# A change to a kernel

A Trainium2 kernel in raw Bass. Each change is traced through the code before it is run; then its result is given, and at the end why.

## The kernel

This version passes the check below. Parts that the changes do not touch are left out, as marked.

~~~python
import math
from contextlib import ExitStack
import numpy as np
import concourse.bass as bass
from concourse import mybir
from concourse.alu_op_type import AluOpType as ALU
F32 = mybir.dt.float32
F32R = mybir.dt.float32r
I32 = mybir.dt.int32
ACT = mybir.ActivationFunctionType
AX = mybir.AxisListType
P = 128
RANGE, LOWEST = 40.0, -28.0
TWO_PI = 6.283185
class Signal:
    def __init__(self, sem, items, by=1):
        self.sem, self.by = sem, by
        self.order = list(items)
        self.value = {item: by * (i + 1) for i, item in enumerate(self.order)}
        self.made = 0
    def of(self, item):
        assert self.order[self.made] == item, (self.sem, self.order[self.made], item)
        self.made += 1
        return self.sem, self.by
    def at(self, item):
        return self.sem, self.value[item]
class Queue:
    def __init__(self, engine):
        self.engine, self.passed = engine, {}
    def wait_ge(self, sem, value):
        if self.passed.get(sem, 0) < value:
            self.engine.wait_ge(sem, value)
            self.passed[sem] = value
class Banks:
    def __init__(self, n, uses):
        self.at = {}
        for i, (use, _) in enumerate(uses):
            self.at[use] = (i % n, uses[i - n][1] if i >= n else None)
def macaron(nc, x, small, gate_w, sw1, sw2, b2_rows, w_experts, w_mem, w_q, w_bd, w_out, out):
    B, T, D = x.shape
    KC = D // P
    E = gate_w.shape[2]
    SH = sw1.shape[2]
    SC = SH // P
    EC = 2
    H = EC * P
    WE = KC * H + EC * D
    K, HH, M, KQ, CW, NV = 32, 8, 8, 4, 4, 24
    ND = K - 4
    KH = K * HH
    HALVES = KH // P
    TB = T // P
    VT = K * NV // P
    KT = P // HH
    QUARTERS = 2 * HALVES
    VH = VT // HALVES
    KPQ = K // KQ
    QH = KQ // HALVES
    STEPS = HALVES * M
# ... lines 60 to 72 left out
    NBS = [(2 * gt * P + E * (P - 1)) // P for gt in GTS]
    NB = max(NBS)
    assert all(JOBS[qs[0]][1] // GB == JOBS[qs[-1]][1] // GB and JOBS[qs[0]][0] == JOBS[qs[-1]][0] for qs in GROUPS)
    ctx = ExitStack()
    with ctx:
        def sb(name, shape, dt=F32):
            return ctx.enter_context(nc.sbuf_tensor(name, shape, dt))
# ... lines 80 to 89 left out
        gT = bias_parts[:, 1, :]
# ... lines 91 to 108 left out
        norm_sb = small_sb[:, SC + 28:SC + 30]
        scale_sb = small_sb[K:2 * K, SC + 30:SC + 31]
        b1_sb = small_sb[:, SC + 32:SC + 32 + EC * E].rearrange("p (c e) -> p c e", c=EC)
        slope = sb("slope", [K, 8])
        turns_sb = sb("turns_sb", [P, KC * (KQ * P + KH + K)])
# ... lines 114 to 120 stand in the diff
        earlier = sb("earlier", [P, P])
        ones = sb("ones", [P, P])
        before = sb("before", [P, E, E])
        steps_of = sb("steps_of", [P, E])
        block_of = sb("block_of", [P, NB])
# ... lines 126 to 154 left out
        slots = sb("slots", [P, 2, NB, 2])
# ... lines 156 to 161 left out
        NK = 3
        kval = sb("kval", [P, NK, T])
        pwx = sb("pwx", [P, HALVES, T])
        outT = sb("outT", [P, HALVES, 2, T])
        NQX = 2
        qx = sb("qx", [P, NQX, 2, T])
# ... lines 168 to 175 left out
        tail_sb = sb("tail_sb", [P, (VT + 2) * T])
        yT = tail_sb[:, 0:VT * T].rearrange("p (v t) -> p v t", v=VT)
        sil = tail_sb[:, VT * T:(VT + 2) * T].rearrange("p (s t) -> p s t", s=2)
        scaled = sil
# ... lines 180 to 182 left out
        misc = ctx.enter_context(nc.psum_tensor("misc", [P, 2, T], F32))
        xps = ctx.enter_context(nc.psum_tensor("xps", [P, 2, T], F32))
# ... lines 185 to 209 left out
        def piece(engine, stage, cost, *after, bank=(), table=None):
            part = stage[-1] if len(stage) > 1 else 0
            if part and (engine, (*stage[:-1], part - 1)) in work:
                after = (*after, (engine, (*stage[:-1], part - 1)))
            work[engine, stage] = (cost, [(a[0], a[1], a[2] if len(a) > 2 else 0.0) for a in after], bank, table)
# ... lines 215 to 238 left out
        def plan_job(q):
            (f, b), g = JOBS[q], GROUP_OF[q]
            second = q != GROUPS[g][0]
            rows, turned_rows = rows_free(("fetch", q))
# ... lines 243 to 256 left out
            kept_rows = [("ACT", ("turn", q, tb)) for tb in range(TB)]
# ... lines 258 to 330 left out
        def plan_head(b):
            rows, turned_rows = rows_free(("a_load", b))
# ... lines 333 to 346 left out
            kept_rows = [("ACT", ("a_turn", b, tb)) for tb in range(TB)]
            before = []
            for i in (HALVES, *range(HALVES)):
                s = ("a_mem", b, i)
                free = [("DVE", ("c_turn", *divmod((HALVES * b + i - NK) * M + M - 1, STEPS)))] \
# ... lines 352 to 359 left out
            piece("DVE", ("a_fall", b), 4.0, ("ACT", ("a_p", b)))
            piece("DVE", ("a_den", b), 5.8, ("DVE", ("a_fall", b)))
            for q in range(KQ):
                s = ("a_q", b, q)
                piece("PE", s, 3.45, *kept_rows, weights, bank=[("misc", ("ACT", s))])
                piece("ACT", s, 0.48, ("PE", s))
                piece("SP", s, 0.5, ("ACT", s), *([("SP", ("c_query", b - 2, STEPS - 1), 3.5)] if b >= 2 else []))
            for half in range(HALVES):
                s = ("a_spread", b, half)
                piece("PE", s, 1.02, ("DVE", ("a_fall", b)),
                      *([("DVE", ("c_scan", b - 1, half * M + M - 1))] if b else []), bank=[("misc", ("ACT", s))])
                piece("ACT", s, 0.48, ("PE", s))
        def plan_step(i):
# ... lines 373 to 379 stand in the diff
                  *([("DVE", ("c_times", *STEPS_OF[i - 1]))] if i else []))
            piece("DVE", ("c_times", b, n), 2.27, ("DVE", ("c_scan", b, n)), ("SP", ("c_query", b, n), 4.5))
            piece("DVE", ("c_sum", b, n), 2.41 if m else 1.2, ("DVE", ("c_times", b, n)),
                  *([] if m or not b else [("PE", ("o_gate", b - 1, half * VH + VH - 1))]))
        def plan_tail(b):
            if b + 1 < B:
                piece("ACT", ("w_tail", b), 0.2, ("PE", ("a_q", b + 1, KQ - 1)), ("PE", ("a_mem", b + 1, 1)))
            rows_before_it = [("PE", ("o_rows", b - 1, TB - 1))] if b else []
            for half in range(HALVES):
                s = ("c_out", b, half)
                if half:
                    free = [("SP", ("c_out", b, 0), 2.4), ("DVE", ("o_mul", b, VH - 1))]
                else:
                    free = [("POOL", ("o_rows", b - 1, tb), 3.6) for tb in range(TB)] if b else []
# ... lines 394 to 406 stand in the diff
                s = ("o_rows", b, tb)
                piece("PE", s, 5.15, ("DVE", ("o_mul", b, VT - 1)), ("ACT", ("w_tail", min(b, B - 2)), 16.0),
                      bank=[("misc", ("ACT", s))])
                summed = []
                if b == B - 1:
                    piece("DVE", ("o_sum", b, tb), 1.5, ("PE", s), ("SP", ("fetch", NJ - 1), 3.6))
# ... lines 413 to 472 stand in the diff
                for engine, stage, time in after:
                    follow[engine, stage].append((k, time))
            done = [k for k in work if not missing[k]]
            count = dict(missing)
            for k in done:
                for n, _ in follow[k]:
                    count[n] -= 1
                    if count[n] == 0:
                        done.append(n)
            assert len(done) == len(work)
            way = {}
            for k in reversed(done):
                way[k] = work[k][0] + max((way[n] + time + HOP for n, time in follow[k]), default=0.0)
# ... lines 486 to 492 stand in the diff
            for k in work:
                made.setdefault(k[0], [])
                free[k[0]] = 0.0
                open_now.setdefault(k[0], [])
# ... lines 497 to 506 stand in the diff
                for engine, ks in open_now.items():
                    at = {k: earliest(k) for k in ks}
                    first = max(free[engine], min(at.values(), default=math.inf))
                    if first < math.inf:
                        choices.append((first, engine, max((k for k in ks if at[k] <= first), key=way.get)))
                at, engine, k = min(choices)
                cost, _, banks, needs = work[k]
                if engine == "ACT" and needs and needs != table:
                    cost, table = cost + 1.3, needs
                free[engine] = ended[k] = at + cost
                made[engine].append(k[1])
                open_now[engine].remove(k)
# ... lines 519 to 526 left out
        HOP = 0.2
# ... lines 528 to 540 left out
        def signal(name, items, by=1):
            return Signal(ctx.enter_context(nc.semaphore(name)), items, by)
# ... lines 543 to 546 left out
        BN = [(b, n) for b in range(B) for n in range(STEPS)]
        BHALF = [(b, half) for b in range(B) for half in range(HALVES)]
        BV = [(b, v) for b in range(B) for v in range(VT)]
# ... lines 550 to 566 left out
        y_made = signal("s_y", BV)
# ... lines 568 to 610 left out
        y_kept = signal("s_y_kept", BV)
        consts = signal("s_consts", range(14))
# ... lines 613 to 628 left out
        a_summed = [signal(f"s_a_summed{tb}", range(B), 16) for tb in range(TB)]
        rows_merged = [signal(f"s_rows_merged{b}", [b], 16) for b in range(B)]
        out_merged = [signal(f"s_out_merged{b}", [b], 16) for b in range(B)]
        small_loaded = signal("s_small_loaded", range(3), 16)
        b2_moved = signal("s_b2_moved", [0], 16)
        shared_loaded = [signal(f"s_shared{i}", [0], 16) for i in range(2)]
        bd_loaded = signal("s_bd_loaded", [0], 16)
        head_loaded = signal("s_head_loaded", [(b, i) for b in staged("w_head", "ACT") for i in range(2)], 16)
# ... lines 637 to 645 stand in the diff
            return [y_added[side].at((g, NBS[g] - 1 - (NBS[g] - 1 - side) % 2)) for side in range(2)]
        def rows_before(use, tb):
            i = TURNS.index(use)
            if i == 0:
                return []
            name, n = TURNS[i - 1]
            return [xn_stored[tb].at(n), turned.at((n, tb))] if name == "fetch" else [q_stored[tb].at(n)]
        def turned_before(use):
            i = TURNS.index(use)
# ... lines 655 to 658 left out
        misc_uses, xps_uses, hps_uses, yps_uses = [], [], [], []
        for s in ORDER:
# ... lines 661 to 676 left out
            elif s[0] == "acc":
                yps_uses.append((s, acc_kept.at(s[1:])))
            elif s[0] == "two":
                yps_uses.append((s, ys_kept.at(s[1:])))
            elif s[0] == "a_turn":
                misc_uses.append((s, an_made.at(s[1:])))
            elif s[0] == "a_mem":
                misc_uses.append((s, convolved.at((*s[1:], CW - 1))))
            elif s[0] == "a_q":
                misc_uses.append((s, qT_made.at(s[1:])))
            elif s[0] == "a_spread":
                misc_uses.append((s, pwx_made.at(s[1:])))
# ... lines 689 to 696 stand in the diff
        hps_turn, yps_turn = Banks(2, hps_uses), Banks(2, yps_uses)
        ctx.enter_context(nc.allow_non_contiguous_dma(reason="small vectors, loaded once"))
        def tensor_program():
            PE = nc.tensor
            pe = Queue(PE)
            def bank_of(turns, use):
                bank, ended = turns.at[use]
                if ended:
                    pe.wait_ge(*ended)
                return bank
            def turn_rows(q, tb):
                bank = bank_of(xps_turn, ("turn", q, tb))
# ... lines 709 to 720 left out
            def gate_logits(q):
                bank = bank_of(xps_turn, ("logits", q))
                pe.wait_ge(*consts.at(5))
# ... lines 724 to 728 left out
            def gate_columns_turn(q):
                bank = bank_of(xps_turn, ("gT", q))
                pe.wait_ge(*consts.at(5))
# ... lines 732 to 735 left out
            def hidden(q, n):
# ... lines 737 to 754 left out
            def count(g):
                bank = bank_of(xps_turn, ("place", g))
                pe.wait_ge(*consts.at(5))
# ... lines 758 to 768 left out
            def turn_block(g, j):
                bank = bank_of(xps_turn, ("x", g, j))
                pe.wait_ge(*placing.at((g, 12)))
                if j % AT_ONCE == 0:
                    js = range(j, min(j + AT_ONCE, NBS[g]))
                    _, places = nc.values_load_multi_w_load_instructions(
# ... lines 775 to 819 left out
            def query_input(b, q):
# ... lines 821 to 823 left out
                for c in range(KC):
                    t = PE.matmul(misc[:, bank, :], wq_sb[:, c, q * P:(q + 1) * P],
                                  xnT[:, c, :], start=c == 0, stop=c == KC - 1)
                t.then_inc(*q_made.of((b, q)))
            def spread_falls(b, half):
                bank = bank_of(misc_turn, ("a_spread", b, half))
                pe.wait_ge(*falling.at((b, 1)))
                PE.matmul(misc[:, bank, :], reps[b % 2][:, half * P:(half + 1) * P], pw[b % 2][:, 1, :],
                          start=True, stop=True).then_inc(*spread_p.of((b, half)))
            def spread_inverse(b, half):
                bank = bank_of(misc_turn, ("c_out", b, half))
# ... lines 835 to 850 stand in the diff
                pe.wait_ge(*y_kept.at((b, VT - 1)))
                for v in range(VT):
                    t = PE.matmul(misc[:, bank, :], yT[:, v, tb * P:(tb + 1) * P], wout_sb[:, v, :],
                                  start=v == 0, stop=v == VT - 1)
                t.then_inc(*rows_made.of((b, tb)))
            pe.wait_ge(*consts.at(1))
            for stage, *at in ORDER:
                if stage == "turn":
                    turn_rows(*at)
                elif stage == "chunks":
                    logit_chunks(*at)
                elif stage == "logits":
# ... lines 863 to 893 left out
        def scalar_program():
            SE = nc.scalar
            act = Queue(SE)
            def keep_x(q, tb):
# ... lines 898 to 901 left out
                SE.copy(xnT[:, :, tb * P:(tb + 1) * P],
                        xps[:, bank, :].rearrange("p (c t) -> p c t", c=KC)).then_inc(*x_kept.of((q, tb)))
            def keep_chunks(q):
# ... lines 905 to 907 left out
                SE.copy(chunks_sb[:, :], xps[:, xps_turn.at["chunks", q][0], :]).then_inc(*chunks_kept.of(q))
# ... lines 909 to 923 left out
            def keep_block(g, j):
# ... lines 925 to 930 left out
                SE.copy(xT[:, j % 2, :, :],
                        xps[:, bank, :].rearrange("p (c t) -> p c t", c=KC)).then_inc(*xT_kept.of((g, j)))
# ... lines 933 to 948 left out
            def keep_sums(g, j):
# ... lines 950 to 956 left out
                SE.activation(ys[:, j % 2, :], yps[:, bank, :], ACT.Copy,
                              scale=slots[:, g % 2, j, 1:2]).then_inc(*ys_kept.of((g, j)))
# ... lines 959 to 984 left out
            def keep_rows(b, tb):
# ... lines 986 to 990 left out
                else:
                    act.wait_ge(*y_kept.at((b, VT - 1)))
                SE.copy(out_row(tb), misc[:, misc_turn.at["o_rows", b, tb][0], :]).then_inc(*rows_kept.of((b, tb)))
            def keep_an(b, tb):
# ... lines 995 to 998 left out
                SE.copy(xnT[:, :, tb * P:(tb + 1) * P],
                        misc[:, bank, :].rearrange("p (c t) -> p c t", c=KC)).then_inc(*an_made.of((b, tb)))
            def keep_q(b, q):
                bank = misc_turn.at["a_q", b, q][0]
                act.wait_ge(*q_made.at((b, q)))
                SE.copy(xin[:, q, :], misc[:, bank, :]).then_inc(*qT_made.of((b, q)))
# ... lines 1005 to 1007 left out
            def keep_falls(b, half):
# ... lines 1009 to 1012 left out
                SE.copy(pwx[:, half, :], misc[:, bank, :]).then_inc(*pwx_made.of((b, half)))
            def waves(b, n):
                s = n % 2
                act.wait_ge(*consts.at(5))
                act.wait_ge(*phase_made.at((b, n)))
                SE.activation(trig[:, s, 0, :], trig[:, s, 1, :], ACT.Abs).then_inc(*abs_made.of((b, n)))
                act.wait_ge(*abs_made.at((b, n)))
                SE.activation(trig[:, s, 1, :], trig[:, s, 1, :], ACT.Sin, scale=TWO_PI)
                SE.activation(trig[:, s, 0, :], trig[:, s, 0, :], ACT.Sin, scale=-TWO_PI,
                              bias=half_pi[:, 0:1]).then_inc(*trig_made.of((b, n)))
# ... lines 1023 to 1029 stand in the diff
                    SE.activation(sil[:, v % 2, :], xps[:, gate, :], ACT.Silu).then_inc(*sil_made.of((b, v)))
                else:
                    SE.activation(sil[64:P, v % 2, :], misc[64:P, value, :], ACT.Silu)
                    SE.activation(sil[0:64, v % 2, :], xps[0:64, gate, :], ACT.Silu).then_inc(*sil_made.of((b, v)))
            def load_head_weights(b):
# ... lines 1035 to 1040 left out
            def load_tail_weights(b):
                act.wait_ge(*q_made.at((b + 1, KQ - 1)))
                act.wait_ge(*mem_made.at((b + 1, 1)))
                SE.dma_start(wout_sb, w_out).then_inc(*tail_loaded.of(b))
            for stage, *at in ORDERS["ACT"]:
# ... lines 1046 to 1085 left out
                elif stage == "w_soft":
                    act.wait_ge(*weighing.at(2))
                    act.wait_ge(*consts.at(5))
                    SE.activation(slope[:, 2:3], slope[:, 1:2], ACT.Exp).then_inc(*slope_exp.of(0))
        def vector_program():
            VE = nc.vector
            vec = Queue(VE)
            def sum_rows_in_place(b, tb):
# ... lines 1094 to 1098 left out
                VE.tensor_tensor(row, row, misc[:, misc_turn.at["o_rows", b, tb][0], :], ALU.add).then_inc(*o_summed.of(tb))
# ... lines 1100 to 1113 left out
            def rank_logits(q):
                bank = xps_turn.at["logits", q][0]
                ts = tiles_of(q)
                vec.wait_ge(*consts.at(5))
# ... lines 1118 to 1164 left out
            def keep_gT(q):
# ... lines 1166 to 1169 left out
                VE.tensor_copy(gT, xps[0:BR, bank, :]).then_inc(*gT_made.of(q))
            def place(g):
# ... lines 1172 to 1230 left out
            def tell_rows(g):
# ... lines 1232 to 1235 left out
                into, rows = into_i[:, g % 2, 0:NBS[g]], rows_i[:, g % 2, 0:NBS[g]]
                VE.tensor_copy(rows, slots[:, g % 2, 0:NBS[g], 0]).then_inc(*rows_told.of((g, 0)))
                vec.wait_ge(*rows_told.at((g, 0)))
                if INTO[g][1] is out_rows and not PAIR_OF[g]:
                    VE.tensor_scalar(into, rows, GR, T, ALU.is_ge, ALU.mult).then_inc(*rows_told.of((g, 1)))
                    vec.wait_ge(*rows_told.at((g, 1)))
                    VE.tensor_tensor(into, into, rows, ALU.add).then_inc(*rows_told.of((g, 2)))
# ... lines 1243 to 1254 left out
            def convolve(b, i):
# ... lines 1256 to 1259 left out
                if i < HALVES and HALVES * b + i >= NK:
                    vec.wait_ge(*phase_made.at(divmod((HALVES * b + i - NK) * M + M - 1, STEPS)))
# ... lines 1262 to 1266 left out
            def log_weights(b):
                p, most = pw[b % 2][:, 0, :], pw[b % 2][:, 1, :]
                none = zero1[b % 2 * 2 * K:(b % 2 * 2 + 1) * K, 0:1].broadcast_to([K, T])
                vec.wait_ge(*convolved.at((b, HALVES, CW - 1)))
                VE.tensor_scalar(s_row, s_row, scale_sb[:, 0:1], 20.0, ALU.mult, ALU.min).then_inc(*p_log.of((b, 0)))
                vec.wait_ge(*p_log.at((b, 0)))
                if b >= 2:
                    vec.wait_ge(*spread_den.at((b - 2, HALVES - 1)))
                VE.scalar_tensor_tensor(p, s_row, -20.0, logw_sb, ALU.max, ALU.add).then_inc(*p_log.of((b, 1)))
                vec.wait_ge(*p_log.at((b, 1)))
                if b >= 2:
                    vec.wait_ge(*spread_p.at((b - 2, HALVES - 1)))
# ... lines 1279 to 1310 left out
            def scan(b, n):
# ... lines 1312 to 1314 left out
                    vec.wait_ge(*imag_made.at(STEPS_OF[STEPS_OF.index((b, n)) - 1]))
                for c in range(2):
                    t = VE.tensor_tensor_scan(run[:, c, :], pwx[:, n // M, :], trig[:, n % 2, c, :], 0.0, ALU.mult,
                                              ALU.add)
# ... lines 1319 to 1325 stand in the diff
                back = bass.AP(run.tensor, run.offset + T, [list(run.ap[0]), [-T, 2], [1, T]])
                VE.tensor_tensor(qx[:, n % NQX, :, :], back, qx[:, n % NQX, :, :],
                                 ALU.mult).then_inc(*imag_made.of((b, n)))
            def add_parts(b, n):
                half, m = divmod(n, M)
                re2, im2 = trig[:, n % 2, :, :], qx[:, n % NQX, :, :]
                re = outT[:, half, 0, :] if m == 0 else re2[:, 0, :]
                im = outT[:, half, 1, :] if m == 0 else im2[:, 0, :]
                if m == 0 and b > 0:
                    vec.wait_ge(*y_made.at((b - 1, half * VH + VH - 1)))
# ... lines 1336 to 1339 left out
            def sum_parts(b, n):
                half = n // M
                re, im = outT[:, half, 0, :], outT[:, half, 1, :]
                vec.wait_ge(*added.at((b, n, 0)))
                VE.tensor_tensor(re, re, trig[:, n % 2, 0, :], ALU.add).then_inc(*out_summed.of((b, n, 0)))
                vec.wait_ge(*added.at((b, n, 1)))
                VE.tensor_tensor(im, im, qx[:, n % NQX, 0, :], ALU.add).then_inc(*out_summed.of((b, n, 1)))
            def scale_output(b, half):
                bank = misc_turn.at["c_out", b, half][0]
# ... lines 1349 to 1355 stand in the diff
                for part in range(2):
                    t = VE.scalar_tensor_tensor(scaled[:, part, :], outT[:, half, part, :],
                                                norm_sb[:, half:half + 1], misc[:, bank, :], ALU.mult, ALU.mult)
                t.then_inc(*out_scaled.of((b, half)))
            def keep_y(b, v):
# ... lines 1361 to 1365 left out
                value, gate = misc_turn.at["o_gate", b, v][0], xps_turn.at["o_gate", b, v][0]
                if v % VH < 2:
                    VE.tensor_tensor(yT[:, v, :], misc[:, value, :], sil[:, v % 2, :],
                                     ALU.mult).then_inc(*y_kept.of((b, v)))
                else:
                    VE.tensor_tensor(yT[0:64, v, :], misc[0:64, value, :], sil[64:P, v % 2, :], ALU.mult)
                    VE.tensor_tensor(yT[64:P, v, :], xps[64:P, gate, :], sil[0:64, v % 2, :],
                                     ALU.mult).then_inc(*y_kept.of((b, v)))
            def soften(i):
                col = [slope[:, j:j + 1] for j in range(8)]
                if i == 0:
                    vec.wait_ge(*consts.at(13))
                    vec.wait_ge(*small_loaded.at(2))
                    VE.tensor_copy(col[0], small_sb[0:K, SC + 31:SC + 32]).then_inc(*weighing.of(0))
# ... lines 1380 to 1457 left out
        def pool_program():
            GE = nc.gpsimd
            pool = Queue(GE)
            def inverse_root(steps, at, mv, rstd, before_it):
                r, v, u = rstd[:, 0, :], rstd[:, 1, :], rstd[:, 2, :]
                pool.wait_ge(*before_it)
                GE.tensor_scalar(v, mv[:, :, 1], 1e-5, None, ALU.add).then_inc(*steps.of((at, 0)))
                pool.wait_ge(*steps.at((at, 0)))
                GE.tensor_tensor(r, v, minus_half[:, :], ALU.pow).then_inc(*steps.of((at, 1)))
                pool.wait_ge(*steps.at((at, 1)))
                GE.tensor_tensor(u, r, r, ALU.mult).then_inc(*steps.of((at, 2)))
                pool.wait_ge(*steps.at((at, 2)))
                GE.tensor_tensor(u, u, v, ALU.mult).then_inc(*steps.of((at, 3)))
                pool.wait_ge(*steps.at((at, 3)))
                GE.tensor_scalar(u, u, -0.5, 1.5, ALU.mult, ALU.add).then_inc(*steps.of((at, 4)))
                pool.wait_ge(*steps.at((at, 4)))
                GE.tensor_tensor(r, r, u, ALU.mult).then_inc(*steps.of((at, 5)))
                pool.wait_ge(*steps.at((at, 5)))
                GE.tensor_tensor(v, mv[:, :, 0], r, ALU.mult).then_inc(*steps.of((at, 6)))
                pool.wait_ge(*steps.at((at, 6)))
                GE.tensor_scalar(v, v, -1.0, None, ALU.mult).then_inc(*steps.of((at, 7)))
            def scatter(g, part):
# ... lines 1480 to 1489 left out
            def bring_rows(g, j):
# ... lines 1491 to 1493 left out
                if PAIR_OF[g]:
                    pool.wait_ge(*rows_filled.at(B - 1))
# ... lines 1496 to 1544 left out
            def tables():
# ... lines 1546 to 1550 left out
                GE.memset(earlier[:, :], 1.0).then_inc(*consts.of(2))
                GE.memset(before[:, :, :], 1.0).then_inc(*consts.of(3))
# ... lines 1553 to 1567 left out
                pool.wait_ge(*consts.at(3))
                GE.affine_select(out=earlier[:, :], in_=earlier[:, :], compare_op=ALU.is_gt, fill=0.0, base=0,
                                 pattern=[[1, P]], channel_multiplier=-1).then_inc(*consts.of(4))
                GE.affine_select(out=before[:, :, :], in_=before[:, :, :], compare_op=ALU.is_gt, fill=0.0, base=0,
                                 pattern=[[1, E], [-1, E]], channel_multiplier=0).then_inc(*consts.of(5))
            def more_tables():
                dist, posn = kval[0:K, 0, :], kval[0:K, 1, :]
                GE.memset(no_rows[:, :, 1], 0.0)
                GE.iota(no_rows[:, :, 0], pattern=[[0, NB]], base=GR, channel_multiplier=1,
                        allow_small_or_imprecise_dtypes=True)
                GE.memset(xs[:, 0, :], 0.0)
                GE.memset(xs[:, 1, :], 0.0).then_inc(*consts.of(6))
                GE.memset(rep_sb[:, :], 0.0).then_inc(*consts.of(7))
                GE.iota(dist, pattern=[[-1, T]], base=T - 1, channel_multiplier=0,
                        allow_small_or_imprecise_dtypes=True).then_inc(*consts.of(8))
                GE.iota(posn, pattern=[[1, T]], base=0, channel_multiplier=0,
# ... lines 1584 to 1591 stand in the diff
                                 pattern=[[0, T]], channel_multiplier=1).then_inc(*consts.of(13))
            GE.memset(minus_half[:, :], -0.5)
            GE.memset(gate_sb[:, :, :], 0.0)
            GE.memset(ident[:, :], 0.0).then_inc(*consts.of(0))
            pool.wait_ge(*consts.at(0))
            GE.affine_select(out=ident[:, :], in_=ident[:, :], compare_op=ALU.not_equal, fill=1.0, base=0,
                             pattern=[[-1, P]], channel_multiplier=1).then_inc(*consts.of(1))
            own = consts.at(1)
            for stage, *at in ORDERS["POOL"]:
                if stage == "load":
# ... lines 1602 to 1630 left out
        def sync_program():
            SP = nc.sync
            sp = Queue(SP)
            def load_rows(q):
                f, b = JOBS[q]
                for tb in range(TB):
                    for end in rows_before(("fetch", q), tb):
                        sp.wait_ge(*end)
                    if q == NJ - 1:
                        sp.wait_ge(*rows_merged[b].at(b))
                    elif f == 2:
                        sp.wait_ge(*row_added[tb % 2].at((b, tb)))
                    SP.dma_start(xin[:, tb, :], row_tile(IN[q], b, tb)).then_inc(*x_loaded[tb].of(q))
            def store_normal(q):
                b = JOBS[q][1]
                if q == B - 1:
                    sp.wait_ge(*rows_filled.at(q))
                for tb in range(TB):
                    sp.wait_ge(*x_normal.at((q, tb)))
                    SP.dma_start(row_tile(xn_rows, b, tb), xin[:, tb, :]).then_inc(*xn_stored[tb].of(q))
            def load_slots(g):
                sp.wait_ge(*scattered[g % 2].at((g, GTS[g] - 1, 1)))
                if g >= 2:
                    sp.wait_ge(*ys_kept.at((g - 2, NBS[g - 2] - 1)))
                    sp.wait_ge(*rows_told.at((g - 2, 0)))
                SP.dma_start(slots[:, g % 2, 0:NBS[g], :],
                             slots_dram[g].rearrange("(p j) c -> p j c", p=P)).then_inc(*slots_loaded[g % 2].of(g))
            def load_attention_rows(b):
                sp.wait_ge(*blocks_added(GROUP_OF[b])[0])
                for tb in range(TB):
                    for end in rows_before(("a_load", b), tb):
                        sp.wait_ge(*end)
                    SP.dma_start(xin[:, tb, :], row_tile(x1_rows, b, tb)).then_inc(*a_loaded[tb].of(b))
            def store_query(b, q):
# ... lines 1665 to 1671 stand in the diff
                SP.dma_start(into, xin[:, q, :]).then_inc(*q_stored[q].of(b))
            def load_query(b, n):
                half, m = divmod(n, M)
                s = n % NQX
                for g in range(QH):
                    sp.wait_ge(*q_stored[half * QH + g].at(b))
                if n >= NQX:
                    sp.wait_ge(*(out_summed if (n - NQX) % M else added).at((b, n - NQX, 1)))
# ... lines 1680 to 1693 stand in the diff
                if q == NJ - 1:
                    for end in blocks_added(EARLIER):
                        sp.wait_ge(*end)
                SP.dma_start(row_tile(SUM[q], b, tb), ys[:, tb % NR, :]).then_inc(*acc_stored[tb % NR].of((q, tb)))
            for stage, *at in ORDERS["SP"]:
                if stage == "fetch":
                    load_rows(*at)
                elif stage == "w_first":
                    SP.dma_start(small_sb[:, :], small).then_inc(*small_loaded.of(0))
                    sp.wait_ge(*consts.at(1))
# ... lines 1704 to 1707 left out
                elif stage == "w_bias":
                    sp.wait_ge(*b2_kept.at(1))
                    SP.dma_start(b2_sb[E + 1:2 * (E + 1), :].bitcast(F32),
                                 b2_raw[E + 1:2 * (E + 1), :]).then_inc(*b2_moved.of(0))
                elif stage == "w_bd":
                    sp.wait_ge(*a_turned.at((0, TB - 1)))
                    SP.dma_start(wbd_sb[:, :, :, :], w_bd).then_inc(*bd_loaded.of(0))
# ... lines 1715 to 1717 left out
                elif stage == "w_rest":
                    sp.wait_ge(*consts.at(6))
# ... lines 1720 to 1729 left out
                elif stage == "w_rows":
                    if at[0] in ROWS_BEHIND:
                        sp.wait_ge(*one_made.at(ROWS_BEHIND[at[0]]))
                    SP.dma_start(batch_rows(x1_rows, at[0]), batch_rows(x, at[0])
                                 ).then_inc(*rows_begun[at[0]].of(at[0]))
                    if at[0] == B - 1:
                        SP.dma_start(batch_rows(xn_rows, B - 1), batch_rows(x, B - 1)).then_inc(*rows_filled.of(B - 1))
# ... lines 1737 to 1748 left out
            for i in range(NR):
                sp.wait_ge(*acc_stored[i].at(acc_stored[i].order[-1]))
            for end in blocks_added(NG - 1):
                sp.wait_ge(*end)
            for b in range(B):
                sp.wait_ge(*out_merged[b].at(b))
# ... lines 1755 to 1764 left out
def laid_out(inputs):
    (x, w_mem, conv_k, w_q, theta, decay, anchor, scale, w_re, w_im, norm, w_out, gate_w, w1, b1, w2, b2,
     sw1, sb1, sw2, sb2) = [np.ascontiguousarray(inputs[name]) for name in _INS]
    D, SH = sw1.shape
    E, _, H = w1.shape
    K, HH, N2 = w_re.shape
    M, NV, KC, EC, SC = theta.shape[4], N2 // 2, D // P, H // P, SH // P
    small = np.zeros((P, SC + 32 + EC * E), np.float32)
    small[:, 0:SC] = sb1.reshape(SC, P).T
# ... lines 1774 to 1780 stand in the diff
        small[:, SC + 4 * i:SC + 4 * i + 4] = taps[i * P:(i + 1) * P]
    small[K:2 * K, SC + 8:SC + 12] = taps[2 * P:]
    small[:, SC + 12:SC + 28] = by_head(theta.reshape(K * HH, M)).reshape(2, P, M).transpose(1, 0, 2).reshape(P, 2 * M)
    small[:, SC + 28:SC + 30] = by_head(norm.reshape(K * HH)).reshape(2, P).T
    small[K:2 * K, SC + 30] = scale
    small[:K, SC + 31] = np.concatenate([decay, anchor])
    small[:, SC + 32:] = b1.reshape(E, EC, P).transpose(2, 1, 0).reshape(P, EC * E)
    rows = np.concatenate([b2, sb2[None, :]], axis=0)
    w_experts = np.concatenate([
        w1.reshape(E, KC, P, H).transpose(2, 0, 1, 3).reshape(P, E, KC * H),
        w2.reshape(E, EC, P, D).transpose(2, 0, 1, 3).reshape(P, E, EC * D)], axis=2)
# ... lines 1792 to 1811 stand in the diff
    return {"x": x, "small": small, "gate_w": tiles(gate_w), "sw1": tiles(sw1), "sw2": tiles(sw2),
            "b2_rows": np.concatenate([rows, rows, rows], axis=0), "w_experts": w_experts, "w_mem": tiles(w_mem),
            "w_q": tiles(w_q), "w_bd": w_bd, "w_out": tiles(w_out)}
def kernel(**inputs):
    import concourse.bacc as bacc
# ... lines 1817 to 1819 left out
    for name, a in laid_out(inputs).items():
        a = np.ascontiguousarray(a)
        arrays[f"in_{name}"] = a
        args.append(nc.dram_tensor(f"in_{name}", a.shape, mybir.dt.from_np(a.dtype),
                                   kind="ExternalInput").ap())
    args.append(nc.dram_tensor("out_rows", inputs["L0_attn_x"].shape, F32, kind="ExternalOutput").ap())
# ... lines 1826 to 1828 left out
~~~

## The check

Each version is built for the chip and then run in the instruction-level simulator with its race detector on. The run must end, and the outputs must be finite and agree with the reference within bounds. A version can fail by a data race, a semaphore race, a deadlock, NaN or inf, wrong values, a read of memory that it has not written, or a refusal by the build. The simulator fills memory that was never written with NaN and refuses most reads of bytes that still belong to an earlier tile. The race detector takes semaphore waits and drains, with what follows from them, as order. Queue order serves between TensorE's matmuls and transposes, except in the row-tile case below; on another engine it does not order a compute instruction's write after an earlier compute instruction's read, whatever the distance. It also counts as data races, when nothing orders them, two engines on one PSUM bank and 32-partition quadrant, reads included; two matmuls from different row tiles of one tiling mode into one bank and quadrant; and two Pool instructions in which different Q7 cores both read or both write the same 16 partitions, the cores being counted from each operand's start partition. A wait on an engine's compute instruction covers its earlier compute instructions. Most reads of SBUF or PSUM bytes last written under another tensor's name are refused, padding included.

## Change 1, to the kernel above

~~~diff
--- before.py
+++ after.py
@@ -114,7 +114,8 @@
         wq_sb = turns_sb[:, 0:KC * KQ * P].rearrange("p (c n) -> p c n", c=KC)
         wmem_sb = turns_sb[:, KC * KQ * P:].rearrange("p (c n) -> p c n", c=KC)
         wout_sb = turns_sb[:, 0:VT * D].rearrange("p (v d) -> p v d", v=VT)
-        wbd_sb = sb("wbd_sb", [P, QUARTERS, 3, P])
+        GATE_TILES = KPQ * NV // 32
+        wbd_sb = sb("wbd_sb", [P, HALVES, 2 * GATE_TILES, 32])
         ident = sb("ident", [P, P])
         rep_sb = sb("rep_sb", [3 * K, KH])
         reps = rep_sb[0:K, :], rep_sb[2 * K:3 * K, :]
@@ -373,7 +374,7 @@
             b, n = STEPS_OF[i]
             half, m = divmod(n, M)
             free = [("DVE", ("c_sum", *STEPS_OF[i - 2]))] if i >= 2 else []
-            piece("SP", ("c_query", b, n), 0.7, *[("SP", ("a_q", b, half * QH + g), 2.5) for g in range(QH)], *free)
+            piece("SP", ("c_query", b, n), 1.3, *[("SP", ("a_q", b, half * QH + g), 2.5) for g in range(QH)], *free)
             piece("DVE", ("c_turn", b, n), 1.17, ("DVE", ("a_mem", b, half)), *free, *([] if i else [("DVE", ("w_soft", 1))]))
             piece("ACT", ("c_turn", b, n), 1.81, ("DVE", ("c_turn", b, n)), table="sin")
             piece("DVE", ("c_scan", b, n), 2.25, ("ACT", ("c_turn", b, n)), ("ACT", ("a_spread", b, half)),
@@ -394,13 +395,17 @@
                 piece("PE", s, 1.05, ("DVE", ("a_den", b)), ("DVE", ("c_scan", b, half * M + M - 1)), *free,
                       bank=[("misc", ("DVE", s))])
                 piece("DVE", s, 1.32, ("PE", s), ("DVE", ("c_sum", b, half * M + M - 1)))
-                piece("SP", s, 2.45, ("DVE", s))
-                for v in range(half * VH, half * VH + VH):
+                piece("SP", s, 4.9, ("DVE", s))
+                v = half * VH
+                made = {v: ("o_gate", b, v), v + 1: ("o_gate", b, v), v + 2: ("o_gate", b, v + 2)}
+                ready = [("SP", ("c_out", b, half), 3.8), ("SP", ("w_bd",), 12.0), *rows_before_it]
+                piece("PE", made[v], 1.85, *ready, *([("PE", ("o_gate", b, v - 1))] if v else []),
+                      bank=[(tile, ("DVE", ("o_mul", b, v + i))) for i in range(2) for tile in ("misc", "xps")])
+                piece("PE", made[v + 2], 0.95, *ready, ("PE", made[v]),
+                      bank=[(tile, ("DVE", ("o_mul", b, v + 2))) for tile in ("misc", "xps")])
+                for v, from_it in made.items():
                     s = ("o_gate", b, v)
-                    ended = ("DVE", ("o_mul", b, v))
-                    piece("PE", s, 1.73, ("SP", ("c_out", b, half), 3.8), ("SP", ("w_bd",), 12.0), *rows_before_it,
-                          bank=[("misc", ended), ("xps", ended)])
-                    piece("ACT", s, 0.49 if v % VH < 2 else 1.0, ("PE", s), *([("DVE", ("o_mul", b, v - 2))] if v >= 2 else []),
+                    piece("ACT", s, 0.49 if v % VH < 2 else 1.0, ("PE", from_it), *([("DVE", ("o_mul", b, v - 2))] if v >= 2 else []),
                           table="sin")
                     piece("DVE", ("o_mul", b, v), 0.6 if v % VH < 2 else 1.25, ("ACT", s))
             for tb in range(TB):
@@ -413,60 +418,6 @@
                     summed = [("DVE", ("o_sum", b, tb))]
                 piece("ACT", s, 0.48, ("PE", s), *summed, *([("POOL", ("o_rows", b, tb - 2), 3.6)] if tb >= 2 else []))
                 piece("POOL", s, 1.0, ("ACT", s), ("POOL", ("m_rows", b), 10.0))
-        PART_OF = {name: part for part, names in (
-            ("job", "fetch load norm turn chunks logits rank gates gT hidden acc"),
-            ("blocks", "place scatter slots rows bring x one mid two add"),
-            ("head", "w_head a_load a_add m_rows a_stats a_norm a_turn a_mem a_p a_fall a_den a_q a_spread"),
-            ("tail", "w_tail c_out o_gate o_mul o_rows o_sum"),
-            ("steps", "c_count c_query c_turn c_scan c_times c_sum")) for name in names.split()}
-        PARTS = {"job": {5: 919, 6: 109},
-                 "blocks": {0: 1024, 1: -103, 3: 117, 4: 338},
-                 "head": {2: -83},
-                 "tail": {0: 2935, 1: 614, 2: 104, 3: -47},
-                 "steps": {2: -410, 3: -366}}
-        KINDS = {("ACT", "a_turn"): -65,
-                 ("ACT", "c_turn"): -718,
-                 ("ACT", "mid"): -139,
-                 ("ACT", "one"): 29,
-                 ("ACT", "turn"): 820,
-                 ("ACT", "x"): 1044,
-                 ("DVE", "a_mem"): 412,
-                 ("DVE", "c_scan"): -1606,
-                 ("DVE", "c_times"): 206,
-                 ("DVE", "c_turn"): 174,
-                 ("PE", "a_mem"): 109,
-                 ("PE", "a_q"): 500,
-                 ("PE", "a_spread"): 55,
-                 ("PE", "a_turn"): -208,
-                 ("PE", "hidden"): -1917,
-                 ("PE", "mid"): 327,
-                 ("PE", "two"): -696,
-                 ("PE", "x"): -418,
-                 ("SP", "acc"): -543}
-        URGENT = {
-            ("ACT", "a_spread"): {1: -174},
-            ("ACT", "mid"): {2: 114},
-            ("ACT", "one"): {1: 276, 2: -63},
-            ("ACT", "two"): {1: -539, 4: -284},
-            ("DVE", "a_fall"): {1: 760},
-            ("DVE", "a_stats"): {3: -61},
-            ("DVE", "c_out"): {1: -201},
-            ("DVE", "c_times"): {1: 192},
-            ("DVE", "c_turn"): {2: 64},
-            ("DVE", "place"): {2: -257, 5: -124},
-            ("PE", "a_mem"): {0: -215, 1: 329, 3: -183},
-            ("PE", "a_q"): {0: -616, 2: -861},
-            ("PE", "a_turn"): {0: 427},
-            ("PE", "c_out"): {2: -384},
-            ("PE", "o_gate"): {3: -14},
-            ("PE", "one"): {6: -1036},
-            ("PE", "x"): {1: 1849, 2: 448, 3: -216, 4: 88},
-            ("POOL", "add"): {0: -447},
-        }
-        def urgency(k):
-            engine, stage, at = k[0], k[1][0], k[1][1] if len(k[1]) > 1 else 0
-            return (URGENT.get((engine, stage), {}).get(at, 0.0) + KINDS.get((engine, stage), 0.0)
-                    + PARTS.get(PART_OF.get(stage), {}).get(at, 0.0))
         def orders():
             follow, missing = {k: [] for k in work}, {k: len(after) for k, (_, after, _, _) in work.items()}
             for k, (_, after, _, _) in work.items():
@@ -486,7 +437,6 @@
             for k in work:
                 if k[0] == "DVE" and k[1][0] in ("c_turn", "c_scan", "c_times", "c_sum", "c_out"):
                     way[k] -= 10000.0
-                way[k] += urgency(k)
             free, table, begun, ended, made = {}, None, {k: 0.0 for k in work}, {}, {}
             turns = {tile: [] for tile in ("misc", "xps", "hps", "yps")}
             open_now = {}
@@ -497,10 +447,12 @@
                 if not missing[k]:
                     open_now[k[0]].append(k)
             def earliest(k):
-                at = begun[k]
+                at, taken = begun[k], {}
                 for tile, _ in work[k][2]:
-                    if len(turns[tile]) >= 2:
-                        at = max(at, ended[turns[tile][-2]] + HOP if turns[tile][-2] in ended else math.inf)
+                    use = len(turns[tile]) + taken.get(tile, 0) - 2
+                    taken[tile] = taken.get(tile, 0) + 1
+                    if use >= 0:
+                        at = max(at, ended[turns[tile][use]] + HOP if turns[tile][use] in ended else math.inf)
                 return at
             for _ in work:
                 choices = []
@@ -637,9 +589,9 @@
         tail_loaded = signal("s_tail_loaded", staged("w_tail", "ACT"), 16)
         a_loaded = [signal(f"s_a_loaded{tb}", range(B), 16) for tb in range(TB)]
         q_stored = [signal(f"s_q_stored{q}", range(B), 16) for q in range(KQ)]
-        q_loaded = [signal(f"s_q_loaded{i}", [(b, n) for b, n in BN if n % NQX == i], 16)
+        q_loaded = [signal(f"s_q_loaded{i}", [(b, n, part) for b, n in BN if n % NQX == i for part in range(2)], 16)
                     for i in range(NQX)]
-        out_moved = [signal(f"s_out_moved{half}", [(b, i) for b in range(B) for i in range(4)], 16)
+        out_moved = [signal(f"s_out_moved{half}", [(b, i) for b in range(B) for i in range(8)], 16)
                      for half in range(HALVES)]
         row_added = [signal(f"s_row_added{i}", [s for s in BTB if s[1] % 2 == i], 16) for i in range(2)]
         def blocks_added(g):
@@ -689,8 +641,10 @@
             elif s[0] == "c_out":
                 misc_uses.append((s, out_scaled.at(s[1:])))
             elif s[0] == "o_gate":
-                misc_uses.append((s, y_kept.at(s[1:])))
-                xps_uses.append((s, y_kept.at(s[1:])))
+                _, b, v = s
+                for both in ((v, v + 1) if v % VH == 0 else (v,)):
+                    misc_uses.append((("o_gate", b, both), y_kept.at((b, both))))
+                    xps_uses.append((("o_gate", b, both), y_kept.at((b, both))))
             elif s[0] == "o_rows":
                 misc_uses.append((s, rows_kept.at(s[1:])))
         misc_turn, xps_turn = Banks(2, misc_uses), Banks(2, xps_uses)
@@ -835,16 +789,28 @@
                 pe.wait_ge(*den_made.at((b, 3)))
                 PE.matmul(misc[:, bank, :], reps[b % 2][:, half * P:(half + 1) * P], pw[b % 2][:, 0, :],
                           start=True, stop=True).then_inc(*spread_den.of((b, half)))
+            def output_tile(into, half, group, kind, t, c):
+                rows = slice(group * 64, group * 64 + 64)
+                return PE.matmul(into[c * 32:(c + 1) * 32, :], wbd_sb[rows, half, kind * GATE_TILES + t, :],
+                                 outT[rows, half, t // 3, :], start=True, stop=True)
             def output_value(b, v):
                 half, j = v // VH, v % VH
-                value, gate = bank_of(misc_turn, ("o_gate", b, v)), bank_of(xps_turn, ("o_gate", b, v))
-                sources = [(j, 0), (j, 2)] if j < 2 else [(0, 1), (1, 1)]
                 pe.wait_ge(*bd_loaded.at(0))
-                pe.wait_ge(*out_moved[half].at((b, 3)))
-                for into, (quarter, tile) in zip((misc[:, value, :], xps[:, gate, :]), sources):
-                    t = PE.matmul(into, wbd_sb[:, 2 * half + quarter, tile, :], outT[:, half, quarter, :],
-                                  start=True, stop=True)
-                t.then_inc(*y_made.of((b, v)))
+                pe.wait_ge(*out_moved[half].at((b, 7)))
+                if j == 0:
+                    values = [misc[:, bank_of(misc_turn, ("o_gate", b, v + i)), :] for i in range(2)]
+                    gates = [xps[:, bank_of(xps_turn, ("o_gate", b, v + i)), :] for i in range(2)]
+                    for kind, into in enumerate((values, gates)):
+                        for c in range(4):
+                            made = [output_tile(into[group], half, group, kind, c, c) for group in range(2)]
+                    for group in range(2):
+                        made[group].then_inc(*y_made.of((b, v + group)))
+                else:
+                    into = misc[:, bank_of(misc_turn, ("o_gate", b, v)), :], xps[:, bank_of(xps_turn, ("o_gate", b, v)), :]
+                    for c in range(4):
+                        for group in range(2):
+                            made = output_tile(into[group], half, group, (c // 2) ^ group, 4 + c % 2, c)
+                    made.then_inc(*y_made.of((b, v)))
             def output_rows(b, tb):
                 bank = bank_of(misc_turn, ("o_rows", b, tb))
                 pe.wait_ge(*tail_loaded.at(min(b, B - 2)))
@@ -1023,7 +989,7 @@
             def output_gate(b, v):
                 value, gate = misc_turn.at["o_gate", b, v][0], xps_turn.at["o_gate", b, v][0]
                 act.wait_ge(*y_made.at((b, v)))
-                act.wait_ge(*out_moved[v // VH].at((b, 3)))
+                act.wait_ge(*out_moved[v // VH].at((b, 7)))
                 if v >= 2:
                     act.wait_ge(*y_kept.at((b, v - 2)))
                 if v % VH < 2:
@@ -1319,7 +1285,7 @@
                 t.then_inc(*scanned.of((b, n)))
             def real_products(b, n):
                 vec.wait_ge(*scanned.at((b, n)))
-                vec.wait_ge(*q_loaded[n % NQX].at((b, n)))
+                vec.wait_ge(*q_loaded[n % NQX].at((b, n, 1)))
                 VE.tensor_tensor(trig[:, n % 2, :, :], run[:, :, :], qx[:, n % NQX, :, :],
                                  ALU.mult).then_inc(*real_made.of((b, n)))
             def imag_products(b, n):
@@ -1349,7 +1315,7 @@
                 vec.wait_ge(*spread_den.at((b, half)))
                 vec.wait_ge(*out_summed.at((b, half * M + M - 1, 1)))
                 if half:
-                    vec.wait_ge(*out_moved[0].at((b, 3)))
+                    vec.wait_ge(*out_moved[0].at((b, 7)))
                 elif b > 0:
                     for i in range(2):
                         vec.wait_ge(*row_added[i].at((b - 1, 2 + i)))
@@ -1584,8 +1550,14 @@
                         allow_small_or_imprecise_dtypes=True).then_inc(*consts.of(9))
                 for i, reps_i in enumerate(reps):
                     pool.wait_ge(*consts.at(9 + i))
-                    GE.affine_select(out=reps_i, in_=reps_i, compare_op=ALU.not_equal, fill=1.0, base=0,
-                                     pattern=[[KPQ, KQ], [0, HH], [1, KPQ]], channel_multiplier=-1).then_inc(*consts.of(10 + i))
+                    for half in range(HALVES):
+                        for part in range(2):
+                            at = half * P + part * 64
+                            spread = GE.affine_select(out=reps_i[:, at:at + 64], in_=reps_i[:, at:at + 64],
+                                                      compare_op=ALU.not_equal, fill=1.0,
+                                                      base=half * QH * KPQ + part * KPQ // 2,
+                                                      pattern=[[KPQ, QH], [0, HH], [1, KPQ // 2]], channel_multiplier=-1)
+                    spread.then_inc(*consts.of(10 + i))
                 GE.affine_select(out=dist, in_=dist, compare_op=ALU.is_gt, fill=0.0, base=ND,
                                  pattern=[[0, T]], channel_multiplier=-1).then_inc(*consts.of(12))
                 GE.affine_select(out=posn, in_=posn, compare_op=ALU.is_ge, fill=0.0, base=-ND,
@@ -1665,7 +1637,7 @@
                 sp.wait_ge(*qT_made.at((b, q)))
                 if b >= 2:
                     for i in range(NQX):
-                        sp.wait_ge(*q_loaded[i].at((b - 2, STEPS - NQX + i)))
+                        sp.wait_ge(*q_loaded[i].at((b - 2, STEPS - NQX + i, 1)))
                 half, g = divmod(q, QH)
                 into = bass.AP(q_dram, ((b % 2 * HALVES + half) * M * QH + g) * HH * 2 * T,
                                [[T, 2 * HH], [QH * HH * 2 * T, M], [1, T]])
@@ -1680,14 +1652,17 @@
                 elif b > 0:
                     sp.wait_ge(*out_summed.at((b - 1, STEPS + n - NQX, 1)))
                 src = bass.AP(q_dram, ((b % 2 * HALVES + half) * M + m) * QH * HH * 2 * T,
-                              [[2 * T, QH * HH], [0, KPQ], [1, 2 * T]])
-                SP.dma_start(qx[:, s, :, :], src).then_inc(*q_loaded[s].of((b, n)))
+                              [[2 * T, QH * HH], [0, KPQ // 2], [1, 2 * T]])
+                for part in range(2):
+                    SP.dma_start(qx[part * 64:(part + 1) * 64, s, :, :], src).then_inc(*q_loaded[s].of((b, n, part)))
             def move_output(b, half):
                 sp.wait_ge(*out_scaled.at((b, half)))
                 for i in range(2):
-                    for part in range(2):
-                        SP.dma_start(outT[part * 64:(part + 1) * 64, half, i, :],
-                                     scaled[i * 64:(i + 1) * 64, part, :]).then_inc(*out_moved[half].of((b, 2 * i + part)))
+                    for group in range(2):
+                        for part in range(2):
+                            into, src = group * 64 + part * 32, i * 64 + group * 32
+                            SP.dma_start(outT[into:into + 32, half, i, :], scaled[src:src + 32, part, :]
+                                         ).then_inc(*out_moved[half].of((b, 4 * i + 2 * group + part)))
             def store_shared(q, tb):
                 b = JOBS[q][1]
                 sp.wait_ge(*acc_kept.at((q, tb)))
@@ -1774,7 +1749,8 @@
     KPQ = K // 4
     def by_head(a):
         rest = a.shape[1:]
-        return a.reshape(K // KPQ, KPQ, HH, *rest).swapaxes(1, 2).reshape(K * HH, *rest)
+        a = a.reshape(2, 2, 2, KPQ // 2, HH, *rest)
+        return np.moveaxis(a, (2, 1, 4, 3), (1, 2, 3, 4)).reshape(K * HH, *rest)
     taps = np.concatenate([by_head(conv_k[:, 0, :].T[:K * HH]), conv_k[:, 0, :].T[K * HH:]])
     w_mem = np.concatenate([by_head(w_mem[:, :K * HH].T).T, w_mem[:, K * HH:]], axis=1)
     for i in range(2):
@@ -1792,20 +1768,21 @@
     KQ = w_q.shape[1] // (2 * M * HH)
     w_q = w_q.reshape(D, KQ, HH, M, 2).transpose(0, 1, 2, 4, 3).reshape(D, KQ * 2 * M * HH)
     W = 8 * NV
-    w_bd = np.zeros((P, 4, 3, P), np.float32)
+    w_bd = np.zeros((2, 2, HH, 4, 2, 2, W), np.float32)
+    values = np.arange(K * NV).reshape(2, 2, W)
+    for half in range(2):
+        for g in range(2):
+            for i in range(2):
+                for k in range(4):
+                    head = 16 * half + 8 * g + 4 * i + k
+                    at = (4 * i + k) * NV
+                    for part, w in enumerate((w_re, w_im)):
+                        for vg in range(2):
+                            w_bd[g, part, :, k, half, vg, at:at + NV] = w[head][:, vg * NV:(vg + 1) * NV]
+    w_bd = w_bd.reshape(P, 2, 2 * W // 32, 32)
     kept_rows = []
-    for g in range(4):
-        full = np.zeros((2, P, W), np.float32)
-        for kk in range(8):
-            for part, w in enumerate((w_re, w_im)):
-                for vg in range(2):
-                    full[vg, part * 64 + kk:part * 64 + 64:8, kk * NV:(kk + 1) * NV] = \
-                        w[8 * g + kk][:, vg * NV:(vg + 1) * NV]
-        w_bd[:, g, 0], w_bd[:, g, 2] = full[0, :, 0:P], full[1, :, 0:P]
-        w_bd[:, g, 1, 0:64], w_bd[:, g, 1, 64:P] = full[g % 2, :, P:W], full[1 - g % 2, :, P:W]
     for half in range(2):
-        a, b = 2 * half * W, (2 * half + 1) * W
-        kept_rows += [*range(a, a + P), *range(b, b + P), *range(a + P, a + W), *range(b + P, b + W)]
+        kept_rows += [*values[half, 0, :P], *values[half, 1, :P], *values[half, 0, P:], *values[half, 1, P:]]
     w_out = w_out[kept_rows]
     def tiles(w):
         return w.reshape(-1, P, w.shape[1]).transpose(1, 0, 2)
~~~

### Trace

1. The hunks in order.
   - `wbd_sb` becomes [P, 2, 12, 32], since `GATE_TILES = KPQ * NV // 32` = 8·24/32 = 6. It was [P, 4, 3, 128].
   - `c_query` cost changes from 0.7 to 1.3.
   - `plan_tail` gives PE one `o_gate` piece for v and v+1 and one for v+2.
   - The urgency tables and the `way[k] +=` line go.
   - `earliest` counts several uses of one PSUM tile in a piece.
   - `q_loaded` gains a `part`, and `out_moved` has 8 items per batch.
   - `misc_uses` and `xps_uses` get two entries at v % VH == 0.
   - `output_value` issues matmuls of 64 rows by 32 columns.
   - ACT, DVE and SP waits are renamed to `(b, 7)` and `(…, 1)`.
   - The replication tables are built in four pieces each.
   - `load_query` issues two DMAs and `move_output` eight.
   - On the host, `by_head`, `w_bd` and `kept_rows` change.

2. Channel layout. Does every producer agree? `by_head` reshapes to (half, g, i, k, hh) and moves axes 2,1,4,3 to 1,2,3,4, which gives (half, i, g, hh, k). The partition within a half is 64i + 32g + 4hh + k, and the head is 16half + 8g + 4i + k.
   The tables use `base=half * QH * KPQ + part * KPQ // 2` = 16half + 4part and pattern [[8,2],[0,8],[1,4]]. That sets column 64part + 32g + 4hh + k to head 16half + 4part + 8g + k, so they agree.
   The query source is `[[2 * T, QH * HH], [0, KPQ // 2], [1, 2 * T]]`: 16·4 = 64 partitions in the order g, hh, k. It is issued once per part with the same source, because the query head is 2half + g. This agrees too. theta, norm, taps and w_mem all pass through `by_head`.

3. Weight layout. `move_output` copies `scaled[64i+32g .. +32, part]` to `outT[64g+32part .. +32, half, i]`. `w_bd` has partition axes (g, part, hh, k), so its row is 64g + 32part + 4hh + k. That is the same row.
   Free axes (half, vg, W) become (half, 12, 32), with index 6·vg + t. Columns `(4i+k)*24` for i = 0 span 0..95, tiles 0..2, and i = 1 takes tiles 3..5; `t // 3` is therefore i. The zeros for other k remove cross terms. The 2·2·8·4 = 128 rows match P, and the DMA into `wbd_sb[:, :, :, :]` has equal shapes.

4. Output assembly, half 0. For v = 0, `output_tile(into[group], half, group, kind, c, c)` fills quadrants c = 0..3 with tiles 0..3, group 0 in v's banks and group 1 in v+1's. Values go to misc and gates to xps.
   For v = 2, group 0 goes to misc with kind `(c // 2) ^ 0`: values in 0..63, gates in 64..127. Group 1 goes to xps: gates in 0..63, values in 64..127.
   ACT takes `misc[64:P]` and `xps[0:64]`, and DVE multiplies `misc[0:64]` by `sil[64:P]` and `xps[64:P]` by `sil[0:64]`. Each value meets its own gate. `kept_rows` lists group 0's first 128, group 1's first 128, then both remainders, the same order.

5. Row tiles. Rows 0..63 and 64..127 are different row tiles; could both write one bank and quadrant? At v = 0 the two misc uses are adjacent in `misc_uses`, and `Banks` gives i % 2, so the banks differ; likewise in xps. At v = 2 misc receives only group 0 and xps only group 1.
   A bank may pass from group 0 (v's gates) to group 1 (v+2), but `bank_of` waits on `y_kept` of the use two back, behind ACT and DVE reads. No such pair remains unordered.

6. Legality. Stationary is [64, 32], moving [64, T], output 32 partitions starting at 0, 32, 64 or 96. The Trainium skill's tensor page ties the tile position to those starts and allows them. `start=True` clears only the written quadrant's bits, and each quadrant gets one matmul, so nothing accumulates.

7. Completion counts on s_y. `VT` = 6 and `VH` = 3, so `.of` runs (b,0), (b,1), (b,2), (b,3)…; pieces run v = 0, 2, 3, 5, and the assertion holds. At v = 0, `made` ends as the two c = 3 gate matmuls, incremented in group order.
   Could group 1's increment meet the wait for (b,0)? The tensor page states that matmuls, row-packed ones included, start and end in program order, and that one increment on the last is sound. That settles the order on the chip; the check's exception for row tiles speaks of queue order, so a small doubt over its treatment of the increments stays.
   At v = 2 only the last matmul increments, and a wait on it covers the earlier ones. `add_parts` of the next batch waits for (b-1, half·3+2), so outT is not overwritten early.

8. Bank waits and deadlock. `o_gate(b,0)` needs two uses in each tile. `earliest` asks for use len-2, then len-1, which are the uses that the two `bank_of` calls wait on. PE v = 2 follows PE v = 0, and v = 3 names v-1 = 2.
   ACT v = 1 depends on `made[1]` = PE piece 0, which exists. A duplicated predecessor for v = 3 is counted twice in `missing` and twice in `follow`, so it reaches zero. `c_sum` refers to v = 2 and 5, both still PE pieces. The lines that append to `turns` are left out. No printed cycle appears.

9. Query DMAs. For n = 0 two DMAs raise `q_loaded[0]` to 32, and `real_products` waits for 32. The pair for n = 2 waits on `added` (b,0,1), which follows that wait, so no foreign increment can fill the count. n = 14 of batch 0 ends at 256. The DMA page warns about two transfers sharing a semaphore; here the waiter asks for the sum of both, so an early part cannot satisfy it. `store_query` waits for part 1 of steps 14 and 15, which covers reads of q_dram in both halves.

10. Output DMAs. Eight increments of 16 give 128 per batch, and PE, ACT and DVE all wait for `(b, 7)`. The destinations 64g + 32part cover 0..127 for each i. The next batch's moves follow its own `out_scaled`, beyond these waits. `scaled` aliases `sil`: ACT writes it only behind `out_moved`, and DVE's half 1 scaling waits for `out_moved[0]` at `(b, 7)`.

11. Does DVE's half 1 write of `scaled` follow its own read of `sil[:, 0, :]` in `o_mul(b,2)`? Besides `out_moved[0]`, the printed waits are `spread_den` and `out_summed` of step 15. The latter covers the read if `o_mul(b,2)` stands before `c_sum(b,15)` on DVE. Eight steps of roughly 6 to 8 µs lie between the halves, and the step pieces have 10000 taken from `way`, so `o_mul` goes first once ready. The new costs delay it by only a few µs. The exact schedule is not printed, so this closes as likely.

12. Pool tables. The four selects per `reps_i` write disjoint 64-column ranges of the same 32 partitions, in place, after `consts.at(9 + i)` covers the memset. Among the four selects of one `reps_i` the same Q7 cores own the same partitions each time, so no cross-core access arises between them. The last select carries the increment to `consts` 10 + i, and the sequence of 14 is kept.

13. Removal of urgency changes only the order that the planner picks. The waits are emitted from the code, and the bank releases are recomputed from `ORDER`.

14. Weighing. Layout, counts and banks all close. The riskiest new access is the pair of row tiles in `output_value`; it is closed by `values`/`gates` giving each group its own bank, with `bank_of` before reuse. The residual risks are a reordered schedule meeting an unprinted wait, and the two row-tile increments on one semaphore. The forecast is a pass.

Verdict before the run: it passes the check (chance of passing: 80 in 100).

### Result

The version failed with a data race.

~~~text
RaceCondition: Single-core race (core 0)
WRITE(tail_sb) without proper synchronization with prior op READ(tail_sb) which is DVE instruction #1136, but this WRITE is only synchronized with DVE instructions through #1134.
Prior Instruction I-11569 : DVE TensorTensor wait:S[s_sil]>=21 out=[dt.float32@tail_sb_set+1024:[[4096, 64], [1, 512]]] in=[dt.float32@misc_set+512:[[1024, 64], [1, 512]], dt.float32@tail_sb_set+265216:[[4096, 64], [1, 512]]] op=AluOpType.mult 
Current Instruction I-11574 : DVE TensorScalarPtr wait:S[s_out_moved0]>=512 out=[dt.float32@tail_sb_set+3072:[[4096, 128], [1, 512]]] in=[dt.float32@outT_set+1024:[[2048, 128], [1, 512]], dt.float32@small_sb_set+33:[[52, 128], [1, 1]], dt.float32@misc_set:[[1024, 128], [1, 512]]] op0=AluOpType.mult reverse0=False op1=AluOpType.mult reverse1=False apply_transpose=False is_tensor_scalar_addr=False is_scalar_tensor_tensor=True is_tensor_tensor_scan=False negate_second_output=False 
~~~

## Trying a fix

Step 11 asks about this pair and wrongly closes it as likely. `s_sil` 21 is (b, v) = (3, 2), so #1136 is `o_mul(3,2)` reading `sil[64:P, 0, :]`; tail offset 3072 in the current write is `scaled[:, 0, :]` of `scale_output(3, 1)`, whose `s_out_moved0` 512 is batch 3's last move. That wait orders only SP's reads. `out_summed` of step 15 covered the `sil` read only while `o_mul(3,2)` stood before `c_sum(3,15)` on DVE; coverage now ends at #1134. The removed `way[k] += urgency(k)`, with the changed costs and pieces, likely reversed those two. The repair must order the write after both `sil` slots' reads under any schedule. A wait for `y_kept` at `(b, VH - 1)` does this and keeps the new schedule. Half 0 already waits through `row_added`.

~~~diff
--- before.py
+++ after.py
@@ -1317,4 +1317,5 @@
                 if half:
                     vec.wait_ge(*out_moved[0].at((b, 7)))
+                    vec.wait_ge(*y_kept.at((b, VH - 1)))
                 elif b > 0:
                     for i in range(2):
~~~

The `y_kept` increment for v = 2 sits on the second multiply, so the wait covers both of its `sil` reads and those of v = 0 and 1. It cannot deadlock: PE's half 1 `c_out` piece already names `o_mul(b, VH - 1)`, and DVE's piece follows PE's. Later increments come after the wait. The message lies in the last batch, so little remains hidden; another accidental order lost in the new schedule is the main risk. Chance of passing: 88 in 100.

The patched version passed the check.

The pass confirms that the added `y_kept` wait closes the reported race; the planner's old order was not shown, and the patched version was not run on a chip. This is a cure: the whole change stays. "That wait orders only SP's reads" is too narrow: the moves follow `out_scaled`, so it also covers DVE through half 0's scaling, though not the later `o_mul`. "only while" is too strong as well: `spread_den` would cover the read if both uses shared a misc bank. That half 0 is covered through `row_added` rests on Pool lines left out, and `B` is not printed, so that batch 3 is the last is not shown.

## Why change 1 failed

The rule comes from the check: outside TensorE, queue order does not order a compute instruction's write after an earlier compute instruction's read. The planner's edge on `o_mul(b, VH - 1)` places pieces but emits no wait.

Before the change, likely, a wait on a later DVE instruction covered the read; that order is not printed.

Chip harm is unclear: the Trainium skill calls VectorE FIFO and measures same-engine stale reads after writes, while this pair is a write after a read, and no run here was on a chip.

The trace in hindsight. Step 11 found the pair and the right condition, then closed it: "The exact schedule is not printed, so this closes as likely." A schedule estimate was taken in place of a wait. The printed `scale_output` had no `y_kept` wait, and the diff deleted `urgency`, so the old order could not be assumed. The -10000 preference orders only pieces that are ready; it cannot hold `c_sum` back for an `o_mul` still awaiting its DMA, PE and ACT.

Step 13 was false in treating waits emitted by the code as enough for any order. Step 10 offered `out_moved[0]` for the `scaled`/`sil` alias; that covers the DMA reads of `scaled`, not DVE's later read of `sil`. Step 14 called the row tiles the riskiest access and feared "an unprinted wait"; the pair left open was step 11's, and its wait was absent from printed code. Step 14's other residual, the row-tile increments, was not reported, and the patched version passes with those lines unchanged.

To carry over. When a change redraws a computed instruction order, check each reused buffer for a wait or drain that orders the write after every earlier reader, on the same queue too for compute instructions of any engine but TensorE; a dependency given to the planner is not a wait.
